# A change to a kernel

A Trainium2 kernel in raw Bass. Each change is traced through the code before it is run; then its result is given, and at the end why.

## The inputs

The reference program's inputs, by name, type and shape:

~~~text
x: float32 [2, 1024, 256]
cond_256: float32 [2, 64]
mask_SxS_bk1: bool [1024, 1024]
L0_cond_rms_w: float32 [256]
L0_cond_wg_W: float32 [256, 8]
L0_cond_wg_b: float32 [8]
L0_cond_gg_W: float32 [64, 8]
L0_cond_gg_b: float32 [8]
L0_cond_W1: float32 [8, 256, 512]
L0_cond_b1: float32 [8, 512]
L0_cond_W2: float32 [8, 512, 512]
L0_cond_b2: float32 [8, 512]
L0_cond_W3: float32 [8, 512, 256]
L0_cond_b3: float32 [8, 256]
L0_attn_Wqkv: float32 [256, 768]
L0_attn_bqkv: float32 [768]
L0_attn_Wg: float32 [256, 682]
L0_attn_bg: float32 [682]
L0_attn_Wu: float32 [256, 682]
L0_attn_bu: float32 [682]
L0_attn_Wd: float32 [682, 256]
L0_attn_bd: float32 [256]
L0_attn_g1: float32 [256]
L0_attn_b1: float32 [256]
L0_attn_g2: float32 [256]
L0_attn_b2: float32 [256]
L0_cond2_Wq: float32 [256, 256]
L0_cond2_Wk: float32 [256, 256]
L0_cond2_Wv: float32 [256, 256]
L0_cond2_Wo: float32 [256, 256]
L0_cond2_rms_scale: float32 [256]
L0_cond2_Wc: float32 [512, 64]
L0_cond2_bc: float32 [512]
L0_ffn_gate_w: float32 [16, 256]
L0_ffn_w_gate: float32 [16, 256, 128]
L0_ffn_w_up: float32 [16, 256, 128]
L0_ffn_w_down: float32 [16, 128, 256]
L0_ffn_sw_gate: float32 [256, 128]
L0_ffn_sw_up: float32 [256, 128]
L0_ffn_sw_down: float32 [128, 256]
~~~

## The kernel

This version passes the check below. Parts that the changes do not touch are left out, as marked.

~~~python
from contextlib import ExitStack
import concourse.bass as bass
from concourse import mybir
ALU = mybir.AluOpType
ACT = mybir.ActivationFunctionType
F32 = mybir.dt.float32
F32R = mybir.dt.float32r
BF16 = mybir.dt.bfloat16
I32 = mybir.dt.int32
U32 = mybir.dt.uint32
U8 = mybir.dt.uint8
AX = mybir.AxisListType
P = 128
GT = 512
ET = 256
PASSES = ((0, 0), (0, 1), (1, 0))
MASKED = -1e30
class Chain:
    def __init__(self, eng, sem):
        self.eng, self.sem, self.base, self.k = eng, sem, 0, 0
# ... lines 21 to 23 left out
    def link(self, ins):
        self.k += 1
        ins.then_inc(self.sem, 1)
        self.eng.wait_ge(self.sem, self.base + self.k)
def adaln_block(nc, d, out):
    T, D = d["x"].shape
    B = d["cond"].shape[0]
    S = T // B
    C = d["cond"].shape[1]
    NT, KC, G = T // P, D // P, T // GT
    TG = GT // P
    NB = NT // B
    E1, _, M1 = d["W1"].shape
    MC = M1 // P
    F = d["Wg"].shape[1]
    FC = -(-F // P)
    FR = F - (FC - 1) * P
    E2, _, H2 = d["w_gate"].shape
    HD = 16
    NH = D // HD
    HC = NH // KC
    LW = D + 2
    QT = S // P
    with ExitStack() as ctx:
# ... lines 48 to 52 left out
        ps = [psum[:, i, :] for i in range(8)]
        ident = sb("ident", [P, P])
        act_hi = sb("act_hi", [P, KC, T], F32R)
        act_lo = sb("act_lo", [P, KC, T], F32R)
        actT = (act_hi, act_lo)
# ... lines 58 to 63 left out
        dve_chain = Chain(None, sem("dve_chain"))
        turned, hi_done, lo_done = sem("tr_turned"), sem("tr_hi"), sem("tr_lo")
        turns_done = [0]
        gate_sems = []
        x_tok = d["x"].rearrange("(i p) d -> p i d", p=P)
        def gate_sem(name):
# ... lines 70 to 79 stand in the diff
            b_in = gate_sem("e1_bin")
            wsp = [gate_sem(f"e1_wsplit{n}") for n in range(4)]
            names = ("whi", "xin", "xset", "xturned", "xhi", "xsplit", "hps", "evac", "hhi", "hsplit", "hdve",
                     "ops", "oadd", "stored", "zeroed")
            (whi, xin, xset, xturned, xhi, xsp, h_ps, evac, h_hi, h_s, h_d,
             o_ps, o_add, stored, zeroed) = (gate_sem(f"e1_{x}") for x in names)
            gathered, half, summed = la_head
            O2, O3 = KC * M1, KC * M1 + MC * M1
            NW = O3 + MC * D
            PARTS = ((0, O2, KC), (O2, O3, MC), (O3, NW, MC))
            CHUNKS = ((0, O2, 0), (O2, (O2 + O3) // 2, 1), ((O2 + O3) // 2, O3, 1), (O3, NW, 2))
            NC = len(CHUNKS)
            CH = 2 * MC
            CP = CH // 2
            TT = ET // P
# ... lines 95 to 112 stand in the diff
                ss, r = sbl("g1_ss", [P, NT]), sbl("g1_r", [P, NT])
                bb = sbl("g1_bias", [P, B, E1])
                z = sbl("g1_z", [P, NT, E1])
                top = sbl("g1_top", [P, NT, 8])
                sm = sbl("g1_sm", [P, NT])
# ... lines 118 to 135 stand in the diff
                at_off = free16[:, 0:W_OFF].rearrange("p (a o) -> p a o", o=P)
                who = [u[:, :, :, :].rearrange("p c i t -> p (c i t)").bitcast(BF16)[:, 0:NT2 * 3 * NB1]
# ... lines 138 to 143 stand in the diff
                assert O3 + (NW - O3) <= KC * T and 6 * KC * D <= O3
                w12 = [[spare[:, 0:O3], sbl("e1_w0l", [P, O3], F32R)], [sbl(f"e1_w1{h}", [P, O3], F32R) for h in "hl"]]
                w3 = [sbl(f"e1_w3{h}", [P, 2, MC, D], F32R) for h in "hl"]
                h1 = [sbl(f"e1_h1{h}", [P, MC, ET], F32R) for h in "hl"]
                h2 = [sbl(f"e1_h2{h}", [P, MC, ET], F32R) for h in "hl"]
                xg, xs = sbl("e1_xg", [P, TT, D]), [sbl(f"e1_xs{h}", [P, KC, ET], F32R) for h in "hl"]
                rows_now, dest_now = sbl("e1_rowsnow", [P, TT], U32), sbl("e1_destnow", [P, TT], U32)
                yo, after = sbl("e1_yo", [P, TT, D]), sbl("e1_after", [P, 1])
# ... lines 152 to 154 left out
                def half_of(par, h, c):
                    o, o_end, _ = CHUNKS[c]
                    if c < NC - 1:
                        return w12[par][h][:, o:o_end]
                    return w3[h][:, par, :, :].rearrange("p m d -> p (m d)")
                def load_weights(sp, e, n):
                    o, o_end, c = PARTS[n]
                    src = d[("W1", "W2", "W3")[n]][e].rearrange("(c p) n -> p c n", p=P)
                    sp.dma_start(raw[:, o:o_end].rearrange("p (c n) -> p c n", c=c), src).then_inc(win[n], 16)
                def first_tile(eng, e):
                    return eng.value_load(tiles[0:1, 1, e:e + 1], min_val=0, max_val=TILES - 1)
                def experts(eng, step):
                    eng.wait_ge(counted, 1)
                    for e in range(E1):
                        count = eng.value_load(tiles[0:1, 0, e:e + 1], min_val=1, max_val=T // ET)
                        first = first_tile(eng, e)
                        with eng.Fori(0, count) as i:
                            step(first + i, e, first, (i + (T // ET - 1)) // (T // ET))
                    return first + count
                @block.sync
                def _(sp):
# ... lines 176 to 191 stand in the diff
                        sp.dma_start(bias12[:, m, :, :], d[f"b{m + 1}_cols"]).then_inc(b_in, 16)
                    sp.wait_ge(sq, NT)
                    for e in range(E1):
                        sp.dma_start(bias3[:, 1 + e, :], d["b3"][e].partition_broadcast(P)).then_inc(b_in, 16)
                    for e in range(1, E1):
                        if e == 2:
                            sp.wait_ge(counted, 1)
                        first = first_tile(sp, e - 1) if e > 1 else 0
                        for n in range(3):
                            for c in range(NC):
                                if CHUNKS[c][2] == n:
                                    sp.wait_ge(wsp[c], first + 1)
                            load_weights(sp, e, n)
                    sp.dma_start(la_raw, d["Wqkv"].rearrange("(k p) n -> p k n", p=P)).then_inc(la_in, 16)
                    for row, src in la_rows:
                        sp.dma_start(row, src.partition_broadcast(P)).then_inc(la_rin, 16)
                    total = first_tile(sp, E1 - 1) + sp.value_load(tiles[0:1, 0, E1 - 1:E1], min_val=1, max_val=T // ET)
                    sp.wait_ge(stored, (total + 2) * (16 * TT))
                    for g in range(G):
                        for n, part in enumerate((y, held)):
                            sp.dma_start(part[:, g * TG:(g + 1) * TG, :],
                                         y_rows[n * T + g * GT:n * T + (g + 1) * GT, :]
                                         .rearrange("(i p) d -> p i d", p=P)).then_inc(gathered[g], 16)
                @block.tensor
                def _(pe):
                    pe.wait_ge(wready, 2)
# ... lines 218 to 232 stand in the diff
                    for k in range(1, NT):
                        pe.matmul(ps[2][:, k * E1:NT * E1], ones[:, :],
                                  sel[:, 0:NT - k, :].rearrange("p i e -> p (i e)"), start=False, stop=k == NT - 1)
                    for k in range(NT):
                        last = pe.matmul(ps[2][:, NT * E1:(NT + 1) * E1], ones[:, :], sel[:, k, :],
                                         start=False, stop=k == NT - 1, skip_group_check=True)
                    last.then_inc(ranked, 1)
                    for part, span in enumerate(SPANS):
                        nb = span.stop - span.start
                        pe.wait_ge(onehot, part + 1)
                        if part == 0:
                            pe.wait_ge(offs, 3)
# ... lines 245 to 247 left out
                        last.then_inc(listed, 1)
                    def turn_rows(n):
                        pe.wait_ge(xin, (n + 1) * (16 * TT))
# ... lines 251 to 278 left out
                    def step(n, e, first, later):
                        par = e % 2
                        pe.wait_ge(wsp[0], first + 1)
# ... lines 282 to 285 left out
                        for c in (1, 2):
                            pe.wait_ge(wsp[c], first + 1)
                        hidden(w12[par], O2, MC, h1, n, 1)
                        pe.wait_ge(wsp[3], first + 1)
                    turn_rows(0)
                    pe.wait_ge(zeroed, 7)
                    n = experts(pe, step)
                    layer3(n, (E1 - 1) % 2)
                    pe.wait_ge(summed, 1)
                    for k in range(KC):
                        for j in range(TG):
                            last = pe.transpose(ps[k][:, j * P:(j + 1) * P], y[:, j, k * P:(k + 1) * P], ident[:, :])
# ... lines 298 to 307 stand in the diff
                        if i:
# ... lines 309 to 314 stand in the diff
                            act.activation(r[:, sl], r[:, sl], ACT.Sqrt).then_inc(root, 1)
                    def weights_hi(par, c, loads):
                        o, o_end, n = CHUNKS[c]
# ... lines 318 to 324 stand in the diff
                    act.nop().then_inc(evac, CH)
                    def rows_hi(n):
                        act.wait_ge(xturned, n + 1)
                        act.activation(xs[0][:, :, :], ps[5][:, :].rearrange("p (k t) -> p k t", k=KC),
                                       ACT.Copy).then_inc(xhi, 1)
                    def step(n, e, first, later):
                        def evacuate(layer):
                            for c in range(layer * MC, (layer + 1) * MC):
# ... lines 333 to 335 left out
                                act.activation(u[:, c // 2, c % 2, :], ps[c // 2][:, (c % 2) * ET:(c % 2 + 1) * ET],
                                               ACT.Relu, bias=bias12[:, layer, e, c % MC:c % MC + 1]).then_inc(evac, 1)
                        evacuate(0)
                        rows_hi(n + 1)
                        if e + 1 < E1:
                            for c in range(NC):
                                if c == NC - 1:
                                    act.wait_ge(o_ps, n + 1)
                                act.wait_ge(wsp[c], n + 1)
# ... lines 345 to 350 left out
                    for i in range(TG):
                        act.activation(y[:, i, :], y[:, i, :], ACT.Copy, scale=top2[:, i, 0:1]).then_inc(half, 1)
                    for k in range(KC):
                        act.wait_ge(turned, k + 1)
                        act.activation(act_hi[:, k, 0:GT], ps[k], ACT.Copy).then_inc(hi_done, 1)
                @block.gpsimd
                def _(pool):
                    pool.memset(ident[:, :], 0.0).then_inc(idn, 1)
                    pool.wait_ge(idn, 1)
                    pool.affine_select(out=ident[:, :], in_=ident[:, :], compare_op=ALU.not_equal, fill=1.0,
                                       base=0, pattern=[[-1, P]], channel_multiplier=1).then_inc(idn, 1)
# ... lines 362 to 368 stand in the diff
                                  allow_small_or_imprecise_dtypes=True).then_inc(idn, 1)
# ... lines 370 to 376 stand in the diff
                                       base=0, pattern=[[1, E1], [-1, E1]], channel_multiplier=0).then_inc(idn, 1)
                    pool.memset(row_of[:, NBLK:LONG // P], 0).then_inc(zeroed, 1)
                    for v in (h2[0][:, :, :], h2[1][:, :, :], w3[0][:, 1, :, :], w3[1][:, 1, :, :]):
                        pool.memset(v.bitcast(F32), 0.0).then_inc(zeroed, 1)
                    pool.memset(yo[:, :, :], 0.0).then_inc(zeroed, 1)
                    pool.nop().then_inc(h_s, CP // 2)
                    def gather(of, at):
                        for j in range(TT):
# ... lines 385 to 390 left out
                    def take_rows(n, k):
                        pool.wait_ge(xturned, n)
                        pool.tensor_copy(rows_now[:, :], row_of[:, bass.ds(n * TT, TT)]).then_inc(xset, 1)
# ... lines 394 to 396 left out
                    def take_dest(n, k):
                        pool.wait_ge(stored, (n + 1) * (16 * TT))
                        pool.tensor_copy(dest_now[:, :], dest_of[:, bass.ds(n * TT, TT)]).then_inc(xset, 1)
                        pool.wait_ge(o_add, n + 2)
                        pool.wait_ge(xset, k)
                        pool.tensor_tensor(after[:, :], io_p[:, :], io_p[:, :], ALU.add)
                        scatter(dest_now)
                    def low_part(n, c):
                        h = (h1, h2)[c // 2]
# ... lines 406 to 416 stand in the diff
                        take_dest(n, 2 * n + 2)
                        low_part(n, 2)
                    pool.wait_ge(zeroed, 6)
# ... lines 420 to 434 stand in the diff
                    n = experts(pool, step)
                    take_dest(n, 2 * n + 1)
                    pool.wait_ge(xin, (n + 2) * (16 * TT))
                    pool.wait_ge(stored, (n + 2) * (16 * TT))
                @block.vector
                def _(dve):
                    ch = dve_chain.on(dve)
                    lanes = lambda v, k: v[:, :, :].rearrange("p i n -> p (i n)").unsqueeze(2).to_broadcast([P, NT2, k])
                    def weights_lo(par, c, done):
                        o, o_end, _ = CHUNKS[c]
                        dve.wait_ge(whi, done)
                        dve.tensor_tensor(half_of(par, 1, c), raw[:, o:o_end], half_of(par, 0, c),
                                          ALU.subtract).then_inc(wsp[c], 1)
# ... lines 448 to 460 stand in the diff
                        dve.tensor_scalar(r[:, some], ss[:, some], 1.0 / D, 1e-6, ALU.mult, ALU.add).then_inc(root_in, 1)
                        dve.wait_ge(root, b + 1)
                        ch.link(dve.reciprocal(r[:, some], r[:, some]))
                        dve.wait_ge(logit, b + 1)
                        ch.link(dve.tensor_tensor(z[:, some, :], ps[3 + b][:, 0:NB * E1].rearrange("p (i e) -> p i e", i=NB),
                                                  r[:, some].unsqueeze(2).to_broadcast([P, NB, E1]), ALU.mult))
                        ch.link(dve.tensor_tensor(z[:, some, :], z[:, some, :],
                                                  bb[:, b, :].unsqueeze(1).to_broadcast([P, NB, E1]), ALU.add))
# ... lines 469 to 475 left out
                        for n in range(2):
                            last = dve.tensor_tensor(oh[:, some, n, :], io[:, :].unsqueeze(1).to_broadcast([P, NB, E1]),
                                                     idf[:, some, n:n + 1].to_broadcast([P, NB, E1]), ALU.is_equal)
                        ch.link(last)
                        dve.tensor_tensor(sel[:, some, :], oh[:, some, 0, :], oh[:, some, 1, :], ALU.add).then_inc(selected, 1)
# ... lines 481 to 516 stand in the diff
                        ch.link(dve.tensor_tensor(v[:, :, 2, :], io_blk[:, span].unsqueeze(1).to_broadcast([P, NT2, nb]),
                                                  lanes(blk, nb), ALU.is_equal))
                        dve.tensor_scalar(v[:, :, 0, :], v[:, :, 2, :], io_p[:, 0:1], None, ALU.mult)
                        ch.link(dve.tensor_tensor(v[:, :, 1, :], v[:, :, 2, :], lanes(io_t, nb), ALU.mult))
                        dve.nop().then_inc(onehot, 1)
                    def index(part):
# ... lines 523 to 526 left out
                        dve.wait_ge(listed, part + 1)
# ... lines 528 to 531 left out
                        dve.tensor_scalar(row_of[:, span], dest_of[:, dst], T - 1, None,
                                          ALU.bitwise_and).then_inc(indexed, 1)
                        ch.link(dve.tensor_tensor(taken[:, span], got[:, 2 * nb:3 * nb], io_spare[:, span], ALU.mult))
                        ch.link(dve.tensor_tensor(taken[:, span], io_spare[:, span], taken[:, span], ALU.subtract))
                        ch.link(dve.tensor_tensor(slot[:, span], slot[:, span], taken[:, span], ALU.add))
                        return dve.tensor_copy(dest_of[:, dst], slot[:, span])
                    def rows_lo(n):
                        dve.wait_ge(xhi, n + 1)
# ... lines 540 to 550 stand in the diff
                    dve.wait_ge(eout, 1)
                    ch.link(dve.tensor_reduce(sm[:, :], top[:, :, :], AX.X, ALU.add))
                    ch.link(dve.reciprocal(sm[:, :], sm[:, :]))
                    ch.link(dve.tensor_tensor(top2[:, :, :], top[:, :, :],
                                              sm[:, :].unsqueeze(2).to_broadcast([P, NT, 8]), ALU.mult))
                    dve.nop().then_inc(gated, 1)
                    dve.nop().then_inc(o_add, 1)
                    dve.nop().then_inc(h_d, CP // 2)
                    def hi(n, c):
# ... lines 560 to 563 left out
                        if c % 2:
                            dve.wait_ge(h_hi, n * CP + c + 1)
                            dve.tensor_tensor(h[1][:, k:k + 2, :], u[:, c, :, :], h[0][:, k:k + 2, :],
                                              ALU.subtract).then_inc(h_d, 1)
                    def output(n, slot):
                        dve.wait_ge(o_ps, n + 1)
                        dve.wait_ge(stored, (n + 1) * (16 * TT))
# ... lines 571 to 598 left out
                    for k in range(KC):
                        dve.wait_ge(hi_done, k + 1)
                        dve.tensor_tensor(act_lo[:, k, 0:GT], ps[k], act_hi[:, k, 0:GT],
                                          ALU.subtract).then_inc(lo_done, 1)
        def weights_split(dve, ch, pairs, done):
            for raw, hi, lo in pairs:
                ch.link(dve.tensor_copy(hi, raw))
                dve.tensor_tensor(lo, raw, hi, ALU.subtract).then_inc(done, 1)
        def norm_root(chain, req, var_ap, tmp, eps, scale=1.0):
            chain.eng.tensor_scalar(tmp, var_ap, scale, eps, ALU.mult, ALU.add).then_inc(req, 1)
        def stage_linear_attention(qp, ff_raw, ff_in, la_rin, w, wsp, bkv, gb, second, la_head):
# ... lines 610 to 615 left out
            rreq, root, densum, scaled, gained = (sem(f"la_{x}") for x in ("rreq", "root", "densum", "scaled", "gained"))
# ... lines 617 to 619 left out
            with ExitStack() as st:
                def sbl(name, shape, dt=F32):
                    return st.enter_context(nc.sbuf_tensor(name, shape, dt))
# ... lines 623 to 655 left out
                def query_lo(eng, n):
                    m, sl = split_at(n)
                    eng.wait_ge(qhi, n + 1)
                    eng.tensor_tensor(qp[1][:, m, sl], qr_sb[:, n % 2, :], qp[0][:, m, sl],
                                      ALU.subtract).then_inc(qlo[n // (NQ // 2)], 1)
                def keys_lo(eng, i):
                    eng.wait_ge(khi, i + 1)
                    eng.tensor_tensor(kt_s[i % 2][1][:, 0:2 * D], kv32[:, i % KS, :], kt_s[i % 2][0][:, 0:2 * D],
                                      ALU.subtract).then_inc(klo[i // (NT // 2)], 1)
                @block.sync
                def _(sp):
# ... lines 667 to 670 left out
                def _(pe):
# ... lines 672 to 720 left out
                    def output(i):
                        if i % NB == 0:
                            pe.wait_ge(kvdone, i // NB + 1)
# ... lines 724 to 729 left out
                    pe.wait_ge(wsp, 1)
# ... lines 731 to 754 left out
                def _(act):
                    def halves(g):
                        act.wait_ge(gathered[g], 16 * 2)
                        for i in range(g * TG, (g + 1) * TG):
                            act.activation(y[:, i, :], y[:, i, :], ACT.Copy, scale=top2[:, i, 0:1]).then_inc(half, 1)
                    def hi(n):
                        k, sl = split_at(n)
                        act.wait_ge(turned, n0 + n + 1)
                        act.activation(act_hi[:, k, sl], turned_bank(n), ACT.Copy).then_inc(hi_done, 1)
                    def query(n):
# ... lines 765 to 767 left out
                        act.activation(qe_sb[:, n % 2, :], bank_of["q", n], ACT.Exp,
                                       bias=bq[:, n % KC:n % KC + 1])
                        act.activation(qr_sb[:, n % 2, :], bank_of["q", n], ACT.Relu,
                                       bias=bq[:, n % KC:n % KC + 1]).then_inc(qact, 1)
# ... lines 772 to 788 left out
                    for g in range(G):
                        act.wait_ge(rreq, g + 1)
                        act.activation(rstd[:, g * TG:(g + 1) * TG], rstd[:, g * TG:(g + 1) * TG], ACT.Sqrt).then_inc(root, 1)
# ... lines 792 to 797 left out
                def _(pool):
# ... lines 799 to 811 left out
                    for g in range(OL):
                        sl = slice(g * TG, (g + 1) * TG)
                        pool.wait_ge(scaled, g + 1)
                        pool.tensor_tensor(y[:, sl, :], y[:, sl, :], group_rows(gb[:, 0, :]), ALU.mult).then_inc(gained, 1)
# ... lines 816 to 818 left out
                def _(dve):
# ... lines 820 to 826 left out
                    def lo(n):
                        k, sl = split_at(n)
                        dve.wait_ge(hi_done, n0 + n + 1)
                        dve.tensor_tensor(act_lo[:, k, sl], turned_bank(n), act_hi[:, k, sl],
                                          ALU.subtract).then_inc(lo_done, 1)
# ... lines 832 to 840 left out
                    def bias(i):
# ... lines 842 to 857 left out
                    def finish(b):
                        dve.wait_ge(kvps, (b + 1) * NB)
# ... lines 860 to 866 left out
                    def output(i):
# ... lines 868 to 874 left out
                        dve.scalar_tensor_tensor(out=y[:, i, :], in0=bank[:, 0:D], scalar=den[:, i:i + 1],
                                                 in1=y[:, i, :], op0=ALU.mult, op1=ALU.add).then_inc(nuse, 1)
# ... lines 877 to 883 left out
                    def norm(g):
                        norm_group(ch, y, g, mv, rstd, root, g + 1)
                        if g < OL:
                            dve.nop().then_inc(scaled, 1)
# ... lines 888 to 927 left out
        def norm_group(ch, src, g, mv, rstd, root, n_root):
            dve = ch.eng
            sl = slice(g * TG, (g + 1) * TG)
            dve.wait_ge(root, n_root)
# ... lines 932 to 940 left out
        def stage_feed_forward(raw, raw_in, pj_raw, pj_in, xk, gb):
            d_in, wsp, gin, bin_, padded = (sem(f"ff_{x}") for x in ("din", "wsplit", "gin", "bin", "padded"))
            xin, biased, xbiased = [sem(f"ff_x{g}") for g in range(G)], sem("ff_biased"), sem("ff_xbiased")
            hps, sil, h32d, hhi, hsp = (sem(f"ff_{x}") for x in ("hps", "silu", "h32", "hhi", "hsplit"))
            ops, used, rreq, root, normed = (sem(f"ff_{x}") for x in ("ops", "used", "rreq", "root", "normed"))
            n0 = turns_done[0]
            turns_done[0] += KC * G
            with ExitStack() as st:
                def sbl(name, shape, dt=F32):
                    return st.enter_context(nc.sbuf_tensor(name, shape, dt))
                rawd = sbl("ff_rawd", [P, FC, D])
                wg = [sbl(f"ff_wg{h}", [P, KC, FC * P], F32R) for h in "hl"]
# ... lines 953 to 963 left out
                def _(sp):
# ... lines 965 to 972 left out
                    for n, name in enumerate(("g2", "be2", "bd")):
                        sp.dma_start(gb[:, n, :], d[name].partition_broadcast(P)).then_inc(gin, 16)
                    for g in range(G):
                        sp.dma_start(xk[:, g * TG:(g + 1) * TG, :], x_tok[:, g * TG:(g + 1) * TG, :]).then_inc(xin[g], 16)
# ... lines 977 to 979 left out
                def _(pe):
                    def up(s):
                        g, m = s // FC, s % FC
                        for v, (wt, bank) in enumerate(((wg, ps[s % 2]), (wu, ps[2 + s % 2]))):
                            if s == 0:
                                pe.wait_ge(wsp, v + 1)
# ... lines 986 to 992 left out
                    def down(g):
                        if g == 0:
                            pe.wait_ge(wsp, 3)
# ... lines 996 to 1024 left out
                def _(act):
                    def hi(g):
                        sl = slice(g * GT, (g + 1) * GT)
                        for k in range(KC):
                            act.wait_ge(turned, n0 + g * KC + k + 1)
                            act.activation(act_hi[:, k, sl], ps[6 + k % 2], ACT.Copy).then_inc(hi_done, 1)
                    def take_root(g):
                        sl = slice(g * TG, (g + 1) * TG)
                        act.wait_ge(rreq, g + 1)
                        act.activation(rstd[:, sl], rstd[:, sl], ACT.Sqrt).then_inc(root, 1)
                    act.wait_ge(bin_, 16 * 4)
                    for s in range(NS):
# ... lines 1037 to 1040 left out
                        act.activation(sl_sb[:, s % 2, :], ps[s % 2], ACT.Silu,
                                       bias=bg[:, m:m + 1]).then_inc(sil, 1)
# ... lines 1043 to 1050 left out
                def _(pool):
# ... lines 1052 to 1054 left out
                    for s in range(NS):
                        g, m = s // FC, s % FC
                        pool.wait_ge(hhi, s + 1)
                        pool.tensor_tensor(hh[1][:, m, :], h32[:, s % 2, :], hh[0][:, m, :],
                                           ALU.subtract).then_inc(hsp, 1)
# ... lines 1060 to 1068 left out
                def _(dve):
# ... lines 1070 to 1134 left out
        def stage_project(raw, w_in, kT, v_tok, n_live, live_at, mbias, pen, identb):
            wsp = sem("pj_wsplit")
            qps, qhi, qlo, vps, vev = (sem(f"pj_{x}") for x in ("qps", "qhi", "qlo", "vps", "vev"))
            m_in, cnt_in, cnt_ps, mready, cset = (sem(f"pj_{x}") for x in ("min", "cntin", "cntps", "mready", "cset"))
            with ExitStack() as st:
                def sbl(name, shape, dt=F32):
                    return st.enter_context(nc.sbuf_tensor(name, shape, dt))
# ... lines 1142 to 1145 left out
                cnt, rc, keys = sbl("pj_cnt", [P, QT]), sbl("pj_rc", [P, QT]), sbl("pj_keys", [P, QT])
                one = sbl("pj_one", [P, P])
                rank, rb, srt = sbl("pj_rank", [P, QT]), sbl("pj_rb", [P, QT]), sbl("pj_srt", [P, 8])
# ... lines 1149 to 1151 left out
                def _(sp):
                    sp.dma_start(m32[:, :, :], d["mask"].rearrange("(q p) t -> p q t", p=P)).then_inc(m_in, 16)
                @block.gpsimd
                def _(pool):
# ... lines 1156 to 1159 left out
                def _(pe):
# ... lines 1161 to 1186 left out
                def _(act):
# ... lines 1188 to 1196 left out
                def _(dve):
# ... lines 1198 to 1236 left out
        def stage_attention(kT, v_tok, n_live, live_at, mbias, pen, identb, load_ahead):
# ... lines 1238 to 1241 left out
            with ExitStack() as st:
                def sbl(name, shape, dt=F32):
                    return st.enter_context(nc.sbuf_tensor(name, shape, dt))
# ... lines 1245 to 1276 left out
                def _(sp):
                    load_ahead(sp)
                @block.tensor
                def _(pe):
# ... lines 1281 to 1341 left out
                def _(act):
# ... lines 1343 to 1364 left out
                def _(pool):
# ... lines 1366 to 1368 left out
                    pool.affine_select(out=hm[:, :], in_=hm[:, :], compare_op=ALU.is_ge, fill=0.0, base=0,
                                       pattern=[[-HD, HC]], channel_multiplier=1).then_inc(init, 1)
                    pool.wait_ge(init, 2)
                    pool.affine_select(out=hm[:, :], in_=hm[:, :], compare_op=ALU.is_ge, fill=0.0, base=HD - 1,
                                       pattern=[[HD, HC]], channel_multiplier=-1).then_inc(init, 1)
# ... lines 1374 to 1379 left out
                    def scale(j, s):
# ... lines 1381 to 1416 left out
                def _(dve):
# ... lines 1418 to 1469 left out
        def stage_condition(xc, comb, pre, loaded, e2_raw, e2_w, e2_in, e2_split):
            raw, wc, cT, bc, rs, gw = pre
# ... lines 1472 to 1477 left out
            with ExitStack() as st:
                def sbl(name, shape, dt=F32):
                    return st.enter_context(nc.sbuf_tensor(name, shape, dt))
# ... lines 1481 to 1484 left out
                lgT = sbl("cd_lgT", [E2, T])
# ... lines 1486 to 1492 left out
                def _(pe):
# ... lines 1494 to 1520 left out
                    def turn_logits(g):
                        pe.wait_ge(flat_out, g + 1)
                        for i in tiles_of(g):
                            last = pe.transpose(ps[6][:, i * E2:(i + 1) * E2], lgT[:, i * P:(i + 1) * P],
                                                ident[0:E2, 0:E2])
                        last.then_inc(lps, 1)
# ... lines 1527 to 1555 left out
                def _(act):
# ... lines 1557 to 1561 left out
                    def logits_out(g):
                        act.wait_ge(flat, g + 1)
                        act.activation(lgT[:, g * GT:(g + 1) * GT], ps[7][0:E2, :], ACT.Copy).then_inc(flat_out, 1)
# ... lines 1565 to 1600 left out
                def _(dve):
# ... lines 1602 to 1680 left out
        def stage_experts2(comb, raw, w, win, wsp):
# ... lines 1682 to 1686 left out
            with ExitStack() as st:
                def sbl(name, shape, dt=F32):
                    return st.enter_context(nc.sbuf_tensor(name, shape, dt))
# ... lines 1690 to 1693 left out
                def _(sp):
# ... lines 1695 to 1708 left out
                def _(pe):
# ... lines 1710 to 1750 left out
                def _(act):
# ... lines 1752 to 1760 left out
                def _(pool):
# ... lines 1762 to 1769 left out
                def _(dve):
# ... lines 1771 to 1815 left out
        qp = [sb(f"qp{h}", [P, KC, T], F32R) for h in "hl"]
# ... lines 1817 to 1825 left out
        def load_ahead(sp):
            raw, wc, cT, bc, rs, gw = pre
# ... lines 1828 to 1845 left out
        e2_w = [[sb(f"e2_w{p}{h}", [P, NW2], F32R) for h in "hl"] for p in range(2)]
# ... lines 1847 to 1886 left out
~~~

## The check

Each version is built for the chip and then run in the instruction-level simulator with its race detector on. The run must end, and the outputs must be finite and agree with the reference within bounds. A version can fail by a data race, a semaphore race, a deadlock, NaN or inf, wrong values, a read of memory that it has not written, or a refusal by the build. The simulator fills memory that was never written with NaN and refuses most reads of bytes that still belong to an earlier tile. The race detector takes semaphore waits and drains, with what follows from them, as order. Queue order serves between TensorE's matmuls and transposes, except in the row-tile case below; on another engine it does not order a compute instruction's write after an earlier compute instruction's read, whatever the distance. It also counts as data races, when nothing orders them, two engines on one PSUM bank and 32-partition quadrant, reads included; two matmuls from different row tiles of one tiling mode into one bank and quadrant; and two Pool instructions in which different Q7 cores both read or both write the same 16 partitions, the cores being counted from each operand's start partition. A wait on an engine's compute instruction covers its earlier compute instructions. Most reads of SBUF or PSUM bytes last written under another tensor's name are refused, padding included.

## Change 1, to the kernel above

~~~diff
--- before.py
+++ after.py
@@ -70,10 +70,10 @@
             gate_sems.append(nc.alloc_semaphore(name=name))
             return gate_sems[-1]
         def stage_experts1(held, la_raw, la_in, la_w, la_split, la_rows, la_rin, spare, la_head):
-            ein_names = ("w", "ident", "wready", "sq", "logit", "cbias", "selected", "ranked", "counted", "offs",
-                         "onehot", "listed", "index", "rootin", "root", "ein", "eout", "gated")
-            (w_in, idn, wready, sq, logit, cbias, selected, ranked, counted, offs,
-             onehot, listed, indexed, root_in, root, ein, eout, gated) = (gate_sem(f"g1_{x}") for x in ein_names)
+            ein_names = ("w", "ident", "wready", "sq", "xsplit", "flat", "flatout", "logit", "cbias", "selected", "ranked", "counted", "offs",
+                         "away", "onehot", "listed", "index", "rootin", "root", "ein", "eout", "gated")
+            (w_in, idn, wready, sq, asplit, flat, flat_out, logit, cbias, selected, ranked, counted, offs,
+             away, onehot, listed, indexed, root_in, root, ein, eout, gated) = (gate_sem(f"g1_{x}") for x in ein_names)
             loaded = [gate_sem(f"g1_xT{g}") for g in range(G)]
             tok_in = [gate_sem(f"g1_x{g}") for g in range(G)]
             win = [gate_sem(f"e1_win{n}") for n in range(3)]
@@ -95,18 +95,20 @@
             NBLK = TILES * TT
             NB1 = 2 * TT
             NT2 = 2 * NT
-            OFFS = NT2 * 5 // 8
+            OFFS = NT2 * 3 // 4
             assert TT * D == GT and 2 * ET == GT and KC * ET == GT
             with ExitStack() as st:
                 def sbl(name, shape, dt=F32):
                     return st.enter_context(nc.sbuf_tensor(name, shape, dt))
-                flat = held[:, :, :].rearrange("p i d -> p (i d)")
-                xT = flat.rearrange("p (k t) -> p k t", k=KC)
+                line = held[:, :, :].rearrange("p i d -> p (i d)")
+                xT = line.rearrange("p (k t) -> p k t", k=KC)
                 u = sbl("e1_u", [P, CP, 2, ET])
                 xk = y
                 junk = sbl("g1_junk", [P, D])
                 wg = sbl("g1_wg", [P, KC, E1])
                 rw = sbl("g1_rw", [P, KC])
+                wgs = [sbl(f"g1_wg{h}", [P, KC, E1], F32R) for h in "hl"]
+                lgT = u[0:E1, :, :, :].rearrange("p c i t -> p (c i t)")
                 bia, bib = sbl("g1_ba", [P, E1]), sbl("g1_bb", [P, E1])
                 gg = sbl("g1_gg", [C, E1])
                 cT, cTb = sbl("g1_cT", [C, B]), sbl("g1_cTb", [C, B, P])
@@ -118,18 +120,18 @@
                 idx, idf = sbl("g1_idx", [P, NT, 8], U32), sbl("g1_idf", [P, NT, 8])
                 io = sbl("g1_iota", [P, E1])
                 oh, ohr = sbl("g1_oh", [P, NT, 2, E1]), sbl("g1_ohr", [P, NT, 2, E1])
-                sel, cnt = sbl("g1_sel", [P, NT, E1], BF16), sbl("g1_cnt", [P, E1])
-                thr, tri8 = sbl("g1_thr", [P, T // ET]), sbl("g1_tri8", [P, E1, E1])
-                cmp_, nt, bt = sbl("g1_cmp", [P, E1, T // ET]), sbl("g1_nt", [P, E1]), sbl("g1_bt", [P, E1])
-                bt2 = sbl("g1_bt2", [P, E1])
-                pf, pb = sbl("g1_pf", [P, NT, 2]), sbl("g1_pb", [P, NT, 2])
+                sel, tri8 = sbl("g1_sel", [P, NT, E1], BF16), sbl("g1_tri8", [P, E1, E1])
+                nt, bt = sbl("g1_nt", [P, E1]), sbl("g1_bt", [P, E1])
+                bt2, cnti = sbl("g1_bt2", [P, E1]), sbl("g1_cnti", [P, E1], U32)
+                pos = sbl("g1_pos", [P, NT, E1])
+                pf = sbl("g1_pf", [P, NT, 2])
                 ones, tri = sbl("g1_ones", [P, P], BF16), sbl("g1_tri", [P, P], BF16)
                 placei, offi, blki = (sbl(f"g1_{x}", [P, NT, 2], U32) for x in ("placei", "offi", "blki"))
-                off, blk = sbl("g1_off", [P, NT, 2]), sbl("g1_blk", [P, NT, 2])
+                off, blk, offn = (sbl(f"g1_{x}", [P, NT, 2]) for x in ("off", "blk", "offn"))
                 io_off, io_blk = sbl("g1_iooff", [P, P], BF16), sbl("g1_ioblk", [P, NBLK])
                 io_p, io_t = sbl("g1_iop", [P, 1]), sbl("g1_iot", [P, NT, 2], BF16)
                 io_spare = sbl("g1_iospare", [P, NBLK])
-                free16 = flat.bitcast(BF16)
+                free16 = line.bitcast(BF16)
                 W_OFF = NT2 * P
                 W_END = W_OFF + NT2 * 3 * (NBLK - NB1)
                 assert W_END <= 2 * KC * T
@@ -138,6 +140,8 @@
                        .rearrange("p (a v k) -> p a v k", v=3, k=NB1),
                        free16[:, W_OFF:W_END].rearrange("p (a v k) -> p a v k", v=3, k=NBLK - NB1)]
                 SPANS = (slice(0, NB1), slice(NB1, NBLK))
+                apart = u[:, :, :, :].rearrange("p c i t -> p (c i t)").bitcast(BF16)[:, NT2 * 3 * NB1:NT2 * 3 * NB1 + (NT2 - OFFS) * P]\
+                    .rearrange("p (a o) -> p a o", o=P)
                 slot, taken = sbl("g1_slot", [P, NBLK]), sbl("g1_taken", [P, NBLK])
                 row_of, dest_of = sbl("g1_rowof", [P, LONG // P], U32), sbl("g1_destof", [P, LONG // P], U32)
                 raw = sbl("e1_raw", [P, NW])
@@ -176,16 +180,13 @@
                     def load_xT(g):
                         sp.dma_start(xT[:, :, g * GT:(g + 1) * GT],
                                      d["xT"].rearrange("(k p) t -> p k t", p=P)[:, :, g * GT:(g + 1) * GT]).then_inc(loaded[g], 16)
-                    load_xT(0)
+                    def load_x(g):
+                        sp.dma_start(xk[:, g * TG:(g + 1) * TG, :], x_tok[:, g * TG:(g + 1) * TG, :]).then_inc(tok_in[g], 16)
                     sp.dma_start(wg[:, :, :], d["wg_W"].rearrange("(k p) e -> p k e", p=P)).then_inc(w_in, 16)
                     sp.dma_start(rw[:, :], d["rms_w_cols"]).then_inc(w_in, 16)
-                    load_xT(1)
-                    sp.dma_start(bia[:, :], d["wg_b"].partition_broadcast(P)).then_inc(w_in, 16)
-                    sp.dma_start(bib[:, :], d["gg_b"].partition_broadcast(P)).then_inc(w_in, 16)
-                    sp.dma_start(gg[:, :], d["gg_W"]).then_inc(w_in, 16)
-                    sp.dma_start(cT[:, :], d["condT"]).then_inc(w_in, 16)
-                    load_xT(2)
-                    load_xT(3)
+                    for load, g in ((load_x, 0), (load_xT, 0), (load_xT, 1), (load_x, 1),
+                                    (load_xT, 2), (load_xT, 3), (load_x, 2), (load_x, 3)):
+                        load(g)
                     for n in range(3):
                         load_weights(sp, 0, n)
                     for m in range(2):
@@ -218,15 +219,23 @@
                     for b in range(B):
                         last = pe.matmul(ps[1][:, b * E1:(b + 1) * E1], cTb[:, b, :], gg[:, :], start=True, stop=True)
                     last.then_inc(cbias, 1)
-                    for i in range(NT):
-                        if i % TG == 0:
-                            pe.wait_ge(loaded[i // TG], 16)
-                        for k in range(KC):
-                            last = pe.matmul(ps[3 + i // NB][:, i % NB * E1:(i % NB + 1) * E1], xT[:, k, i * P:(i + 1) * P], wg[:, k, :],
-                                             start=k == 0, stop=k == KC - 1)
-                        if i % NB == NB - 1:
+                    pe.wait_ge(idn, 13)
+                    def turn_logits(g):
+                        pe.wait_ge(flat_out, g + 1)
+                        for i in range(g * TG, (g + 1) * TG):
+                            last = pe.transpose(ps[3 + i // NB][:, i % NB * E1:(i % NB + 1) * E1], lgT[:, i * P:(i + 1) * P],
+                                                ident[0:E1, 0:E1])
+                        if g % (NB // TG) == NB // TG - 1:
                             last.then_inc(logit, 1)
-                    pe.wait_ge(idn, 14)
+                    for g in range(G):
+                        pe.wait_ge(asplit, g + 1)
+                        for n, (k, (a, b)) in enumerate((k, p) for k in range(KC) for p in PASSES):
+                            last = pe.matmul(ps[(0, 2, 5, 6)[g]][0:E1, :], wgs[a][:, k, :], actT[b][:, k, g * GT:(g + 1) * GT],
+                                             start=n == 0, stop=n == 3 * KC - 1)
+                        last.then_inc(flat, 1)
+                        if g:
+                            turn_logits(g - 1)
+                    turn_logits(G - 1)
                     pe.wait_ge(selected, B)
                     pe.matmul(ps[2][:, 0:NT * E1], tri[:, :], sel[:, :, :].rearrange("p i e -> p (i e)"),
                               start=True, stop=False)
@@ -298,10 +307,15 @@
                         last.then_inc(turned, 1)
                 @block.scalar
                 def _(act):
-                    for g in range(G):
-                        act.dma_start(xk[:, g * TG:(g + 1) * TG, :], x_tok[:, g * TG:(g + 1) * TG, :]).then_inc(tok_in[g], 16)
+                    act.dma_start(gg[:, :], d["gg_W"]).then_inc(w_in, 16)
+                    act.dma_start(cT[:, :], d["condT"]).then_inc(w_in, 16)
+                    act.dma_start(bia[:, :], d["wg_b"].partition_broadcast(P)).then_inc(w_in, 16)
+                    act.dma_start(bib[:, :], d["gg_b"].partition_broadcast(P)).then_inc(w_in, 16)
                     act.wait_ge(idn, 2)
                     act.activation(warm[:, :], ident[:, 0:1], ACT.Sqrt)
+                    def logits_out(g):
+                        act.wait_ge(flat, g + 1)
+                        act.activation(lgT[:, g * GT:(g + 1) * GT], ps[(0, 2, 5, 6)[g]][0:E1, :], ACT.Copy).then_inc(flat_out, 1)
                     for i in range(NT):
                         if i % TG == 0:
                             act.wait_ge(tok_in[i // TG], 16)
@@ -309,6 +323,13 @@
                             act.wait_ge(sq, i)
                         act.activation(junk[:, :], xk[:, i, :], ACT.Square,
                                        accum_out=ss[:, i:i + 1]).then_inc(sq, 1)
+                        if i == TG - 1:
+                            logits_out(0)
+                        if i == 2 * TG - 1:
+                            logits_out(1)
+                        if i == 3 * TG - 1:
+                            logits_out(2)
+                            logits_out(3)
                         if i % NB == NB - 1:
                             sl = slice(i + 1 - NB, i + 1)
                             act.wait_ge(root_in, i // NB + 1)
@@ -318,7 +339,14 @@
                         act.wait_ge(win[n], 16 * loads)
                         act.activation(half_of(par, 0, c), raw[:, o:o_end], ACT.Copy).then_inc(whi, 1)
                     act.wait_ge(zeroed, 6)
-                    for c in range(NC):
+                    weights_hi(0, 0, 1)
+                    act.wait_ge(offs, 1)
+                    for a in range(OFFS, NT2):
+                        act.activation(apart[:, a - OFFS, :], io_off[:, :], ACT.Square,
+                                       bias=offn[:, a // 2, a % 2:a % 2 + 1]).then_inc(away, 1)
+                    act.wait_ge(away, NT2 - OFFS)
+                    act.activation(at_off[:, OFFS:NT2, :], apart[:, :, :], ACT.Relu, scale=-1.0, bias=1.0).then_inc(offs, 1)
+                    for c in range(1, NC):
                         weights_hi(0, c, 1)
                     act.wait_ge(ein, 1)
                     act.activation(top[:, :, :], top[:, :, :], ACT.Exp).then_inc(eout, 1)
@@ -362,7 +390,7 @@
                     pool.memset(ones[:, :], 1.0).then_inc(idn, 1)
                     pool.memset(tri[:, :], 1.0).then_inc(idn, 1)
                     pool.memset(tri8[:, :, :], 1.0).then_inc(idn, 1)
-                    for v, pattern, base, per in ((io, [[1, E1]], 0, 0), (thr, [[ET, T // ET]], 0, 0), (io_off, [[1, P]], 0, 0),
+                    for v, pattern, base, per in ((io, [[1, E1]], 0, 0), (io_off, [[1, P]], 0, 0),
                                                   (io_blk, [[1, NBLK]], TT, 0), (io_p, [[1, 1]], 0, 1),
                                                   (io_spare, [[P, NBLK]], 2 * T, 1)):
                         pool.iota(v[:, :], pattern=pattern, base=base, channel_multiplier=per,
@@ -370,7 +398,7 @@
                     pool.iota(io_t[:, :, :], pattern=[[1, NT], [NT, 2]], base=0, channel_multiplier=0,
                               allow_small_or_imprecise_dtypes=True).then_inc(idn, 1)
                     pool.iota(dest_of[:, 0:TT], pattern=[[P, TT]], base=2 * T + TILES * ET, channel_multiplier=1).then_inc(idn, 1)
-                    pool.wait_ge(idn, 13)
+                    pool.wait_ge(idn, 12)
                     pool.affine_select(out=tri[:, :], in_=tri[:, :], compare_op=ALU.is_gt, fill=0.0,
                                        base=0, pattern=[[1, P]], channel_multiplier=-1).then_inc(idn, 1)
                     pool.affine_select(out=tri8[:, :, :], in_=tri8[:, :, :], compare_op=ALU.is_gt, fill=0.0,
@@ -406,11 +434,6 @@
                         pool.wait_ge(h_hi, n * CP + c + 1)
                         pool.tensor_tensor(h[1][:, 0:2, :], u[:, c, :, :], h[0][:, 0:2, :],
                                            ALU.subtract).then_inc(h_s, 1)
-                    def weights_lo(c):
-                        o, o_end, _ = CHUNKS[c]
-                        pool.wait_ge(whi, c + 1)
-                        pool.tensor_tensor(half_of(0, 1, c), raw[:, o:o_end], half_of(0, 0, c),
-                                           ALU.subtract).then_inc(wsp[c], 1)
                     def step(n, e, first, later):
                         low_part(n, 0)
                         take_rows(n + 2, 2 * n + 1)
@@ -420,15 +443,8 @@
                     scatter(dest_of)
                     pool.wait_ge(sq, NT)
                     pool.memset(bias3[:, 0, :], 0.0).then_inc(zeroed, 1)
-                    for c in range(2):
-                        weights_lo(c)
-                    pool.wait_ge(offs, 1)
-                    for a in range(OFFS, NT2):
-                        last = pool.tensor_scalar(at_off[:, a, :], io_off[:, :], off[:, a // 2, a % 2:a % 2 + 1], None, ALU.is_equal)
-                    last.then_inc(offs, 1)
                     pool.wait_ge(indexed, 1)
                     gather(row_of, 0)
-                    weights_lo(2)
                     pool.wait_ge(xturned, 1)
                     gather(row_of, TT)
                     pool.wait_ge(indexed, 3)
@@ -448,13 +464,23 @@
                     dve.wait_ge(w_in, 96)
                     for k in range(KC):
                         last = dve.tensor_scalar(wg[:, k, :], wg[:, k, :], rw[:, k:k + 1], None, ALU.mult)
-                    last.then_inc(wready, 1)
+                    ch.link(last)
+                    ch.link(dve.tensor_copy(wgs[0][:, :, :], wg[:, :, :]))
+                    dve.tensor_tensor(wgs[1][:, :, :], wg[:, :, :], wgs[0][:, :, :], ALU.subtract).then_inc(wready, 1)
                     dve.tensor_copy(cTb[:, :, :], cT[:, :].unsqueeze(2).to_broadcast([C, B, P])).then_inc(wready, 1)
                     ch.link(dve.tensor_tensor(bia[:, :], bia[:, :], bib[:, :], ALU.add))
+                    def halves(g):
+                        sl = slice(g * GT, (g + 1) * GT)
+                        dve.wait_ge(loaded[g], 16)
+                        ch.link(dve.tensor_copy(act_hi[:, :, sl], xT[:, :, sl]))
+                        dve.tensor_tensor(act_lo[:, :, sl], xT[:, :, sl], act_hi[:, :, sl],
+                                          ALU.subtract).then_inc(asplit, 1)
+                    for g in range(G):
+                        halves(g)
                     dve.wait_ge(cbias, 1)
                     ch.link(dve.tensor_tensor(bb[:, :, :], ps[1][:, 0:B * E1].rearrange("p (b e) -> p b e", b=B),
                                               bia[:, :].unsqueeze(1).to_broadcast([P, B, E1]), ALU.add))
-                    dve.wait_ge(idn, 15)
+                    dve.wait_ge(idn, 14)
                     for b in range(B):
                         some = slice(b * NB, (b + 1) * NB)
                         dve.wait_ge(sq, (b + 1) * NB)
@@ -481,36 +507,29 @@
                     ch.link(dve.tensor_copy(sm[:, :], top[:, :, 0]))
                     dve.tensor_tensor(top[:, :, :], top[:, :, :], sm[:, :].unsqueeze(2).to_broadcast([P, NT, 8]),
                                       ALU.subtract).then_inc(ein, 1)
+                    dve.wait_ge(whi, 1)
+                    weights_lo(0, 0, 1)
                     dve.wait_ge(ranked, 1)
-                    rank = ps[2][:, 0:NT * E1].rearrange("p (i e) -> p i e", i=NT)
+                    ch.link(dve.tensor_scalar(cnti[:, :], ps[2][:, NT * E1:(NT + 1) * E1], float(ET - 1), None, ALU.add))
+                    ch.link(dve.tensor_scalar(cnti[:, :], cnti[:, :], ET.bit_length() - 1, None, ALU.logical_shift_right))
+                    ch.link(dve.tensor_copy(nt[:, :], cnti[:, :]))
+                    ch.link(dve.tensor_scalar(nt[:, :], nt[:, :], 1.0, None, ALU.max))
+                    ch.link(dve.tensor_tensor(tri8[:, :, :], tri8[:, :, :],
+                                              nt[:, :].unsqueeze(1).to_broadcast([P, E1, E1]), ALU.mult))
+                    ch.link(dve.tensor_reduce(bt[:, :], tri8[:, :, :], AX.X, ALU.add))
+                    ch.link(dve.tensor_scalar(bt2[:, :], bt[:, :], float(ET), float(ET), ALU.mult, ALU.add))
+                    ch.link(dve.tensor_tensor(pos[:, :, :], ps[2][:, 0:NT * E1].rearrange("p (i e) -> p i e", i=NT),
+                                              bt2[:, :].unsqueeze(1).to_broadcast([P, NT, E1]), ALU.add))
                     for n in range(2):
-                        last = dve.tensor_tensor(ohr[:, :, n, :], oh[:, :, n, :], rank, ALU.mult)
+                        last = dve.tensor_tensor(ohr[:, :, n, :], oh[:, :, n, :], pos[:, :, :], ALU.mult)
                     ch.link(last)
                     ch.link(dve.tensor_reduce(pf[:, :, :], ohr[:, :, :, :], AX.X, ALU.add))
                     ch.link(dve.tensor_copy(placei[:, :, :], pf[:, :, :]))
                     ch.link(dve.tensor_scalar(offi[:, :, :], placei[:, :, :], P - 1, None, ALU.bitwise_and))
+                    ch.link(dve.tensor_scalar(blki[:, :, :], placei[:, :, :], P.bit_length() - 1, None, ALU.logical_shift_right))
                     ch.link(dve.tensor_copy(off[:, :, :], offi[:, :, :]))
-                    dve.nop().then_inc(offs, 1)
-                    for a in range(OFFS):
-                        last = dve.tensor_scalar(at_off[:, a, :], io_off[:, :], off[:, a // 2, a % 2:a % 2 + 1], None, ALU.is_equal)
-                    last.then_inc(offs, 1)
-                    ch.link(dve.tensor_copy(cnt[:, :], ps[2][:, NT * E1:(NT + 1) * E1]))
-                    ch.link(dve.tensor_tensor(cmp_[:, :, :], cnt[:, :].unsqueeze(2).to_broadcast([P, E1, T // ET]),
-                                              thr[:, :].unsqueeze(1).to_broadcast([P, E1, T // ET]), ALU.is_gt))
-                    ch.link(dve.tensor_reduce(nt[:, :], cmp_[:, :, :], AX.X, ALU.add))
-                    ch.link(dve.tensor_scalar(nt[:, :], nt[:, :], 1.0, None, ALU.max))
-                    ch.link(dve.tensor_tensor(tri8[:, :, :], tri8[:, :, :],
-                                              nt[:, :].unsqueeze(1).to_broadcast([P, E1, E1]), ALU.mult))
-                    ch.link(dve.tensor_reduce(bt[:, :], tri8[:, :, :], AX.X, ALU.add))
-                    ch.link(dve.tensor_scalar(bt2[:, :], bt[:, :], float(TT), float(TT), ALU.mult, ALU.add))
-                    for n in range(2):
-                        last = dve.tensor_tensor(ohr[:, :, n, :], oh[:, :, n, :], bt2[:, :].unsqueeze(1).to_broadcast([P, NT, E1]),
-                                                 ALU.mult)
-                    ch.link(last)
-                    ch.link(dve.tensor_scalar(blki[:, :, :], placei[:, :, :], P.bit_length() - 1, None, ALU.logical_shift_right))
-                    ch.link(dve.tensor_reduce(pb[:, :, :], ohr[:, :, :, :], AX.X, ALU.add))
+                    dve.tensor_scalar(offn[:, :, :], off[:, :, :], -1.0, None, ALU.mult).then_inc(offs, 1)
                     ch.link(dve.tensor_copy(blk[:, :, :], blki[:, :, :]))
-                    ch.link(dve.tensor_tensor(blk[:, :, :], blk[:, :, :], pb[:, :, :], ALU.add))
                     def one_hot(part):
                         span, v = SPANS[part], who[part]
                         nb = span.stop - span.start
@@ -540,11 +559,15 @@
                         dve.tensor_tensor(xs[1][:, :, :], ps[5][:, :].rearrange("p (k t) -> p k t", k=KC),
                                           xs[0][:, :, :], ALU.subtract).then_inc(xsp, 1)
                     one_hot(0)
+                    dve.tensor_tensor(at_off[:, 0:OFFS, :], io_off[:, :].unsqueeze(1).to_broadcast([P, OFFS, P]),
+                                      lanes(off, P)[:, 0:OFFS, :], ALU.is_equal).then_inc(offs, 1)
                     ch.link(dve.tensor_copy(tiles[:, 0, :], nt[:, :]))
                     ch.link(dve.tensor_copy(tiles[:, 1, :], bt[:, :]))
                     dve.nop().then_inc(counted, 1)
                     ch.link(index(0))
                     one_hot(1)
+                    weights_lo(0, 1, 2)
+                    weights_lo(0, 2, 3)
                     rows_lo(0)
                     index(1).then_inc(indexed, 1)
                     weights_lo(0, 3, NC)
~~~

### Trace

1. The hunks, in order.
- Names: adds `asplit`, `flat`, `flat_out`, `away`.
- Buffers: `OFFS` goes from 20 to 24 of 32; view `flat` becomes `line`; adds `wgs` and `lgT` (in `u`).
- Buffers: `thr`, `cnt`, `cmp_`, `pb` go; `cnti`, `pos`, `offn` and `apart` (in `u`) come.
- sync: loads of `xk` move here from ACT, and four small loads move to ACT.
- tensor: logits as [E1, 512] in banks 0, 2, 5, 6, transposed into banks 3 and 4.
- scalar: `logits_out`, then eight one-hot rows by Square and Relu.
- gpsimd: one iota fewer, `idn` counts shifted, `weights_lo` and its `at_off` rows removed.
- vector: splits of `wg` and `xT`, new block arithmetic, `weights_lo` for chunks 0 to 2.

2. Sizes. `TT * D == GT` with ET 256 gives TT=2, D=256, KC=2. G=4 from the four loads gives T=2048, NT=16, NT2=32. `h = (h1, h2)[c // 2]` over `low_part(n, 0)` and `low_part(n, 2)` points to CP=MC=4. The rank width `top` of 8 suggests E1=8, and two `load_xT` groups per half suggest B=2, NB=8. `u` holds 4*2*256 = 2048 fp32 per partition.
 - `lgT` needs 2048 columns, an exact fit.
 - NB1=4, so `who[0]` takes bf16 elements 0..383 and `apart` 384..1407, out of 4096. They are disjoint.

3. `idn` counts. ident memset 1, select 2, ones 3, tri 4, tri8 5, five iotas 6..10, `io_t` 11, `dest_of` 12. `pool.wait_ge(idn, 12)` therefore covers all of them; tri is 13 and tri8 is 14. PE waits 13 before transposing with `ident` and reading `tri`; the Vector engine waits 14 before `tri8`. Every increment is Pool's, so no other source can meet a wait early.

4. `w_in` and `wready`. Two DMAs on sync and four on ACT give 96, the full count, so `dve.wait_ge(w_in, 96)` means that all have landed. `wg` scaling is linked, the copy to `wgs[0]` is linked, and the subtract increments `wready`; `cTb` makes 2. PE's `wait_ge(wready, 2)` covers both `wgs` halves and `cTb`.

5. Can PE, ACT and DVE block one another over logits? PE g=0 waits `asplit` 1, runs six matmuls into `ps[0]`, and sets `flat` 1. At g=1 it fills `ps[2]`, sets `flat` 2, and `turn_logits(0)` waits `flat_out` 1.
 - ACT after i=3 does `logits_out(0)`; after i=7 `logits_out(1)`, and only then waits `root_in` 1.
 - DVE does all four `halves` first, needing DMAs alone, then `root_in` after `sq` 8, then `root` 1, then `logit` 1.
 - `logit` 1 comes from `turn_logits(1)` in g=2, needing `flat_out` 2, which ACT gave before its root wait.
 - After i=11 ACT waits `flat` 3 and 4. PE g=3 issues flat 4 before `turn_logits(2)`; the only earlier wait, `flat_out` 2, is met.
 - `turn_logits(3)` needs `flat_out` 4, giving `logit` 2. There is no cycle.

6. PSUM. The four groups use separate banks, so no group overwrites one being read by ACT. `ps[2]` is rewritten by the rank matmuls after `selected` B, which needs `logit` 2, hence `flat_out` 4: ACT's read has ended. DVE reads `ps[3]` after `logit` 1 while PE writes `ps[4]`, a different bank. `ps[1]` is read after `cbias`, and PE writes nothing there in the printed code. All logit transposes have K=8 at partition 0, one row tile. Every group has a `start` at its first matmul, n=0, and its stop at n=5.

7. Is `act_hi` free to hold halves? `spare` may be a view of it; its binding is left out. If it is, `weights_hi(0, 0, 1)` writes there. ACT reaches that line only after `wait_ge(flat, 4)`, so PE has finished all matmuls on `actT`, and those followed DVE's `asplit`. Either binding is ordered. The later write of `act_hi[:, k, 0:GT]` comes after `turned`, far later on PE.

8. `held` reuse. `at_off` and `who[1]` overwrite `xT`. Its only readers now are the DVE halves. DVE's own writes come after it waited `logit`, which descends from `asplit` 4 through PE; so the earlier reads are ordered before them by a semaphore, not by queue order. ACT's rows follow `offs` 1, from the same DVE stream.

9. `u` reuse. PE reads `lgT` until `logit` 2. DVE writes `who[0]` after that wait. ACT writes `apart` after `offs` 1, set after `ranked`. Then Relu's read of `apart` against the later `evacuate(0)` writes of `u` on ACT: queue order does not serve there. But Relu increments `offs`, PE waits `offs` 3, and hidden-layer matmuls follow on PE; the evacuation's wait lines are left out, yet it reads their PSUM banks, and `rows_hi(0)`, if called first, waits `xturned`. That relation is closed by PE's `offs` wait.

10. `offs` values. DVE `offn` gives the first, ACT's Relu and DVE's `at_off[:, 0:OFFS, :]` the other two, in either order. ACT's wait for 1 precedes its own increment, and DVE's second follows its first on one engine. Three needs all. `away` reaches 8 from eight Squares, and the wait for 8 precedes the Relu that reads them.
 - ACT reads `io_off`, written by Pool, having waited only `idn` 2. DVE's `idn` 14 comes before `offs` 1, so the write is visible.

11. One-hot values. Square gives (o - off)^2: 0 at the match, at least 1 elsewhere, bf16 rounding never below 1. Relu(1 - v) is exactly 1 or 0. `bias=1.0` is an immediate; the ScalarE page of the Trainium skill allows scale and bias as immediates or [P, 1] operands. How the builder encodes a nonzero constant is not printed.

12. Placement arithmetic. `cnti` = (count + 255) >> 8, since 256.bit_length()-1 = 8. Count 0 gives 0, 1 gives 1, 256 gives 1, 257 gives 2; the old threshold count gives the same. `bt2` = 256*bt + 256, so `pos` = rank + 256*(bt+1). Masked and summed, `pos >> 7` = (rank >> 7) + 2*bt + 2, equal to the old `blki + pb` with TT=2. `pos & 127` equals rank & 127. All values lie far under 2^24. Each producer is linked before its reader; `blki` is linked before `blk`, and `blk` before `one_hot(0)`. `offn` is read by ACT alone.

13. Weight halves. DVE does chunk 0 after `whi` 1, before waiting `ranked`; ACT issues that before its `offs` wait, so neither blocks. ACT then gives `whi` 2..4 once `offs` 1 is there. DVE's chunks 1 and 2 come after `one_hot(1)`, so PE's second `listed` is not held up; Pool's gather needs only `indexed` 1. `rows_lo(0)` needs `xhi` from that gather. From these splits `wsp[c]` gets one increment each, all DVE's, and sync's reload of `raw` waits on it; that covers ACT's read through `whi`.

14. Removed Pool waits: `whi` 1..3 and `offs` 1. Pool's remaining work, `gather(row_of, 0)`, has its own `indexed` wait; nothing printed used the others. The names `thr`, `cnt`, `cmp_`, `pb` do not appear in the printed remainder.

15. Precision: three passes drop only the low-by-low product, so logits stay close to fp32. Space grows by about 350 bytes per partition; the total cannot be formed here.

16. Weighing. No fault was found. The riskiest new access is ACT's write of `apart` and `at_off` over `lgT` and `xT`; `act.wait_ge(offs, 1)`, behind DVE's `logit` waits, closes it. What remains is a near tie in routing, or a builder limit on the constant bias or on space. The forecast is that the check will be passed.

Verdict before the run: it passes the check (chance of passing: 83 in 100).

### Result

The version passed the check. It also gave the right result on a Trainium2 chip.

## Why change 1 passed

A near version deadlocked:

~~~text
DeadlockException: Deadlock detected!
simulate(): machine quiescent with 14 timeline(s) still parked — deadlock:
  Core 0: DVE waits for ACT, ACT waits for DVE.
  The program has branches, so an instruction said to be still to come may never run.
  Core 0: DVE is stuck at I-3575 (EventSemaphore, just before kernel.py:461): e1_whi (Sem152) is 0 and must be >= 1. ACT I-2116 (Activation, kernel.py:346) would add 1, but comes 10 instructions after I-2104, where ACT is stuck; 31 more instructions would add to it.
  Core 0: A
~~~

From that version to this one:

~~~diff
--- before.py
+++ after.py
@@ -335,4 +335,10 @@
                             act.wait_ge(root_in, i // NB + 1)
                             act.activation(r[:, sl], r[:, sl], ACT.Sqrt).then_inc(root, 1)
+                    def weights_hi(par, c, loads):
+                        o, o_end, n = CHUNKS[c]
+                        act.wait_ge(win[n], 16 * loads)
+                        act.activation(half_of(par, 0, c), raw[:, o:o_end], ACT.Copy).then_inc(whi, 1)
+                    act.wait_ge(zeroed, 6)
+                    weights_hi(0, 0, 1)
                     act.wait_ge(offs, 1)
                     for a in range(OFFS, NT2):
@@ -341,10 +347,5 @@
                     act.wait_ge(away, NT2 - OFFS)
                     act.activation(at_off[:, OFFS:NT2, :], apart[:, :, :], ACT.Relu, scale=-1.0, bias=1.0).then_inc(offs, 1)
-                    def weights_hi(par, c, loads):
-                        o, o_end, n = CHUNKS[c]
-                        act.wait_ge(win[n], 16 * loads)
-                        act.activation(half_of(par, 0, c), raw[:, o:o_end], ACT.Copy).then_inc(whi, 1)
-                    act.wait_ge(zeroed, 6)
-                    for c in range(NC):
+                    for c in range(1, NC):
                         weights_hi(0, c, 1)
                     act.wait_ge(ein, 1)
~~~

The easiest place to break it was the order of two waits on ACT and the Vector engine. On the Vector engine, `dve.wait_ge(whi, 1)` and `weights_lo(0, 0, 1)` stand before `dve.wait_ge(ranked, 1)` and before the `offn` instruction that gives the first `offs`. ACT must therefore supply `whi` 1 without needing `offs`. It does: `weights_hi(0, 0, 1)` stands before `act.wait_ge(offs, 1)`, and what it waits for, `zeroed` 6 and the first weight load, does not come from that later Vector work. The other chunks, `for c in range(1, NC)`, follow the `offs` work, and their Vector counterparts come after `one_hot(1)`.

In the near version all of `weights_hi` stood after `act.wait_ge(offs, 1)`. Its message shows the ring: DVE stuck with `e1_whi` at 0 needing 1, while ACT I-2116, which would add it, comes 10 instructions after I-2104, where ACT is stuck. The part that would name ACT's semaphore is cut off; likely it is `offs`, since that wait stands ahead of the `whi` increments there and the moved lines cure it. The rule, from the code and the message: a wait that blocks an engine's stream must not stand ahead of an increment that its own supplier has to wait for before it can supply that wait. The chip result was right for this version; the near version on a chip is not run.

The trace in hindsight. The forecast was right. Step 13 decided it: "ACT issues that before its `offs` wait, so neither blocks", which rules out exactly the ring of the near version, though step 16 ranked another access as riskiest.

Step 5 is false in "the only earlier wait, `flat_out` 2, is met": before `flat` 4 PE also passes `idn` 13, `asplit` 1 to 4 and `flat_out` 1; all are met.

Step 13 is false in "Pool's gather needs only `indexed` 1": `pool.wait_ge(zeroed, 6)` and `pool.wait_ge(sq, NT)` stand before it as well.

Step 6 is false in "PE writes nothing there in the printed code": the `cbias` matmuls write `ps[1]` before that read, and `pe.transpose(ps[k]...)` with KC=2 writes it again after `summed`; neither overlaps the read.

Step 10 is false in "having waited only `idn` 2": ACT has also passed `act.wait_ge(zeroed, 6)`, and Pool's memsets behind that count follow its iotas.

Step 14 is false in saying that `cnt` does not appear in the printed remainder: `stage_project` has `cnt, rc, keys = sbl("pj_cnt", [P, QT])`, a separate local buffer, so the removal is harmless.

Steps 7 and 9 rested partly on left-out lines. The result settles, for this version, the doubts over space and the constant bias in the build and over routing near ties on the inputs run.

To carry over. When a split of weight work moves between engines, check for each new wait that the supplier's increment stands ahead of every wait in the supplier's stream that depends on what the waiting engine does after that new wait.
